# Retiming the layer-norm pieces inside the attention loop and reordering the PSUM bank ring of the projection products

A Trainium2 kernel in raw Bass, reviewed for correctness before it was run.

## The reference

~~~python
import numpy as np
import jax
import jax.numpy as jnp
def _softmax(x, axis=-1):
    return jax.nn.softmax(x, axis=axis)
def _gelu(x):
    return jax.nn.gelu(x, approximate=True)
def _silu(x):
    return jax.nn.silu(x)
def _sigmoid(x):
    return jax.nn.sigmoid(x)
def _layernorm(x, axis=-1, eps=1e-05):
    m = jnp.mean(x, axis=axis, keepdims=True)
    v = jnp.var(x, axis=axis, keepdims=True)
    return (x - m) / jnp.sqrt(v + eps)
def _scatter_add(tgt, idx, src, axis=0):
    return tgt.at[idx].add(src)
def _segment_sum(src, seg, n):
    return jax.ops.segment_sum(src, seg, n)
kernel_name = 'mk_hybrid_d1_jaxref_r4_dce767'
def setup_inputs(seed: int=0):
    np.random.seed(seed)
    _w = jnp.asarray
    def _L0_attn_a_setup():
        import jax, jax.numpy as jnp
        import numpy as np
        B, L, D, H = (8, 1024, 256, 16)
        DK = D // H
        key = jax.random.key(seed)
        x = jax.random.normal(key, (B, L, D), dtype=jnp.float32)
        return {'x': x}
    _L0_attn_a_in = _L0_attn_a_setup()
    def _L0_attn_b_setup():
        import jax, jax.numpy as jnp
        import numpy as np
        import math
        B, T, C = (4, 512, 256)
        H, DQK, DV = (16, 64, 64)
        key = jax.random.key(seed)
        k1, k2, k3, k4, k5 = jax.random.split(key, 5)
        x_q = jax.random.normal(k1, (B, T, C), dtype=jnp.float32)
        w_q = jax.random.normal(k2, (H, DQK, C), dtype=jnp.float32) / math.sqrt(C)
        w_k = jax.random.normal(k3, (H, DQK, C), dtype=jnp.float32) / math.sqrt(C)
        w_v = jax.random.normal(k4, (H, DV, C), dtype=jnp.float32) / math.sqrt(C)
        w_o = jax.random.normal(k5, (DV * H, C), dtype=jnp.float32) / math.sqrt(C)
        return {'x_q': x_q, 'w_q': w_q, 'w_k': w_k, 'w_v': w_v, 'w_o': w_o}
    _L0_attn_b_in = _L0_attn_b_setup()
    def _L0_ffn_setup():
        import jax, jax.numpy as jnp
        import numpy as np
        NUM_EXPERTS = 8
        EXPERT_CAPACITY = 2.0
        DIM = 256
        HIDDEN_DIM = 1024
        key = jax.random.key(seed)
        k_x, k_g, k_w1, k_w2 = jax.random.split(key, 4)
        n, t, d, f, e = (8, 256, DIM, HIDDEN_DIM, NUM_EXPERTS)
        x = jax.random.normal(k_x, (n, t, d), dtype=jnp.float32)
        gate_w = jax.random.normal(k_g, (e, d), dtype=jnp.float32) * 0.02
        w1 = jax.random.normal(k_w1, (e, d, f), dtype=jnp.float32) * 0.02
        w2 = jax.random.normal(k_w2, (e, f, d), dtype=jnp.float32) * 0.02
        return {'x': x, 'gate_w': gate_w, 'w1': w1, 'w2': w2}
    _L0_ffn_in = _L0_ffn_setup()
    _d = {'L0_attn_a_x': _L0_attn_a_in['x'], 'L0_attn_b_w_q': _L0_attn_b_in['w_q'], 'L0_attn_b_w_k': _L0_attn_b_in['w_k'], 'L0_attn_b_w_v': _L0_attn_b_in['w_v'], 'L0_attn_b_w_o': _L0_attn_b_in['w_o'], 'L0_ffn_gate_w': _L0_ffn_in['gate_w'], 'L0_ffn_w1': _L0_ffn_in['w1'], 'L0_ffn_w2': _L0_ffn_in['w2']}
    _x0 = _d['L0_attn_a_x']
    _d['L0_attn_a_x'] = jax.random.normal(jax.random.fold_in(jax.random.key(seed), 1), (4, 1024, 256), dtype=_x0.dtype)
    del _x0
    return _d
def reference(L0_attn_a_x, L0_attn_b_w_q, L0_attn_b_w_k, L0_attn_b_w_v, L0_attn_b_w_o, L0_ffn_gate_w, L0_ffn_w1, L0_ffn_w2):
    def _L0_attn_a_ref(x):
        import jax, jax.numpy as jnp
        import numpy as np
        B, L, D, H = (8, 1024, 256, 16)
        DK = D // H
        Bx, Lx, Dx = x.shape
        xh = x.reshape(Bx, Lx, H, DK).transpose(0, 2, 1, 3)
        m = xh.mean(axis=(0, 1))
        angle = jnp.clip(m @ m.T, -jnp.pi, jnp.pi)
        logits = jnp.sin(angle * 0.5) ** 2
        attn = jax.nn.softmax(logits, axis=-1)
        out = jnp.einsum('ij,bhjd->bhid', attn, xh)
        return out.transpose(0, 2, 1, 3).reshape(Bx, Lx, Dx)
    def _L0_attn_b_ref(x_q, w_q, w_k, w_v, w_o):
        import jax, jax.numpy as jnp
        import numpy as np
        import math
        B, T, C = (4, 512, 256)
        H, DQK, DV = (16, 64, 64)
        q = jnp.einsum('ntc,hdc->nhtd', x_q, w_q)
        k = jnp.einsum('ntc,hdc->nhtd', x_q, w_k)
        v = jnp.einsum('ntc,hdc->nhtd', x_q, w_v)
        a = jnp.einsum('nhtd,nhsd->nhts', q, k) / math.sqrt(q.shape[3])
        t = a.shape[2]
        causal_forbidden = jnp.arange(t)[:, None] < jnp.arange(t)[None, :]
        a = jnp.where(causal_forbidden[None, None], -jnp.inf, a)
        a = jax.nn.softmax(a, axis=3)
        y = jnp.einsum('nhts,nhsd->nthd', a, v).reshape(a.shape[0], t, -1)
        return y @ w_o
    def _L0_ffn_ref(x, gate_w, w1, w2):
        import jax, jax.numpy as jnp
        import numpy as np
        NUM_EXPERTS = 8
        EXPERT_CAPACITY = 2.0
        DIM = 256
        HIDDEN_DIM = 1024
        n, t, d = x.shape
        e = gate_w.shape[0]
        k = int(EXPERT_CAPACITY * t / e)
        scores = jnp.einsum('ntd,ed->nte', x, gate_w)
        probs = jax.nn.softmax(scores, axis=-1)
        g, m = jax.lax.top_k(probs.transpose(0, 2, 1), k)
        batch_idx = jnp.arange(n)[:, None, None]
        xin = x[batch_idx, m]
        h = jnp.einsum('nekd,edf->nekf', xin, w1)
        h = jax.nn.gelu(h, approximate=False)
        h = jnp.einsum('nekf,efd->nekd', h, w2)
        out_tok = g[..., None] * h
        out = jnp.zeros((n, t, d), dtype=x.dtype).at[batch_idx, m].add(out_tok)
        return out
    x = L0_attn_a_x
    x = x + _L0_attn_a_ref(_layernorm(x, axis=-1))
    x = x + _L0_ffn_ref(_layernorm(x, axis=-1), L0_ffn_gate_w, L0_ffn_w1, L0_ffn_w2)
    x = x + _L0_attn_b_ref(_layernorm(x, axis=-1), L0_attn_b_w_q, L0_attn_b_w_k, L0_attn_b_w_v, L0_attn_b_w_o)
    x = x + _L0_ffn_ref(_layernorm(x, axis=-1), L0_ffn_gate_w, L0_ffn_w1, L0_ffn_w2)
    return x
_drawn_inputs = setup_inputs
def setup_inputs(seed=0):
    import zlib
    import numpy as np
    out = dict(_drawn_inputs(seed))
    spreads = {}
    factors = {}
    for name, (base, spread) in spreads.items():
        noise = np.random.default_rng([zlib.crc32(name.encode()), seed]).standard_normal(out[name].shape)
        drawn = base * np.exp(spread * noise) if base else spread * noise
        out[name] = jnp.asarray(drawn.astype(out[name].dtype))
    for name, factor in factors.items():
        out[name] = (out[name] * factor).astype(out[name].dtype)
    return out
~~~

## The kernel before

This version passed the check below.

Parts that the change does not touch are left out, as marked.

~~~python
from contextlib import ExitStack
import numpy as np
import concourse.bass as bass
from concourse import mybir
F32 = mybir.dt.float32
F32R = mybir.dt.float32r
BF16 = mybir.dt.bfloat16
I32 = mybir.dt.int32
U32 = mybir.dt.uint32
ALU = mybir.AluOpType
ACT = mybir.ActivationFunctionType
AX = mybir.AxisListType
P = 128
BANK = 512
EPS = 1e-5
NEG = -3.0e38
DMA = 16
ROW_STEPS = (
    ("max", ((4, 0),), 1), ("score", ((0, 0),), 2), ("max", ((5, 0),), 3), ("score", ((0, 1), (0, 3)), 0),
    ("max", ((5, 1), (1, 0)), 1), ("score", ((1, 0),), 2), ("max", ((6, 0),), 3), ("score", ((1, 1),), 0),
    ("max", ((7, 0),), 1), ("score", ((0, 2), (1, 6)), 2), ("max", ((7, 1),), 3), ("score", ((1, 2),), 0),
    ("score", ((1, 3),), 1), ("max", ((2, 0), (0, 0)), 2), ("score", ((1, 4),), 3), ("max", ((6, 1), (4, 1)), 0),
    ("score", ((1, 5), (1, 7)), 1), ("max", ((3, 0),), 2),
)
LAST_STEPS = tuple(("score", ((c, kt),), (4 * c + kt + 1) % 4) for c in range(2) for kt in range(4 * (c + 1)))
SHARED = ((0, 0),), ((0, 1), (0, 3)), ((0, 2), (1, 6)), ((1, 5), (1, 7))
# ... lines 27 to 42 left out
class Kernel:
    def __init__(self, nc, ctx, x, w_q, w_k, w_v, w_o, gate_w, w1, w2, out):
# ... lines 45 to 59 left out
        scratch = lambda name, shape: nc.dram_tensor(name, shape, F32, kind="Internal").ap()
# ... lines 61 to 63 left out
        self.psum = ctx.enter_context(nc.psum_tensor("psum", [P, 8 * BANK], F32))
# ... lines 65 to 70 left out
    def sem(self, name):
        return self.ctx.enter_context(self.nc.semaphore(name))
    def sbuf(self, stack, name, shape, dtype=F32):
        self.n_names += 1
        return stack.enter_context(self.nc.sbuf_tensor(f"{name}_{self.n_names}", shape, dtype))
    def semaphores(self):
        s, many = self.sem, lambda name, n: [self.sem(f"{name}{i}") for i in range(n)]
        B = self.B
# ... lines 79 to 140 left out
    def mix_tiles(self, st):
        c = lambda name, shape, dtype=F32: self.sbuf(st, name, shape, dtype)
        B, NBLK, D = self.B, self.NBLK, self.D
# ... lines 144 to 154 left out
    def route_tiles(self, st):
        t, sb = {}, lambda n, s, d=F32: self.sbuf(st, n, s, d)
        B, NBLK, D, E = self.B, self.NBLK, self.D, self.E
# ... lines 158 to 190 left out
    def expert_tiles(self, st, t, layer):
        sb = lambda n, s, d=F32: self.sbuf(st, n, s, d)
        weights = lambda name: sb(name, [P, 2, self.DT * self.F], F32R)
        rows = lambda: [sb("f_xg", [P, self.D]) for _ in range(8)]
        def inner():
            t["xhi"], t["xlo"] = sb("f_xhi", [P, self.DT, BANK], F32R), sb("f_xlo", [P, self.DT, BANK], F32R)
# ... lines 197 to 199 left out
        if layer:
# ... lines 201 to 206 left out
            t["wst"] = self.stage_tile(st)
            t["xg"] = rows()
            t["whi"] = [weights("f_whi")] + whi
        else:
# ... lines 211 to 214 left out
            sb("f_room", [P, 480 + 5 * self.L])
            t["xg"] = rows()
            t["whi"] = [weights("f_whi"), second[0]]
            t["wlo"] = [weights("f_wlo"), second[1]]
    def attention_tiles(self, st):
        t, sb = {}, lambda n, s, d=F32: self.sbuf(st, n, s, d)
        L, D, NBLK, DT, DH, NHP, KPC = self.L, self.D, self.NBLK, self.DT, self.DH, self.NHP, self.KPC
        t["heads"] = [None] * 2
        def heads(n):
            t["heads"][n] = {m: sb("t_" + m, [P, L], F32R) for m in ("khi", "klo", "qhi", "qlo")}
        early = t["early"] = {}
        t["xy"] = sb("t_xy", [P, NBLK, D])
        self.early_tiles(st, True, early)
        t["xhi"], t["xlo"] = sb("t_xThi", [P, DT, L], F32R), sb("t_xTlo", [P, DT, L], F32R)
        t["wq"] = [sb("t_wq", [P, 2, DT, P], F32R) for _ in range(2)]
# ... lines 230 to 267 left out
        sb("t_room", [P, 64])
        self.early_tiles(st, False, early)
        return t
    def early_tiles(self, st, room, t):
        L, E, NBLK, KPC = self.L, self.E, self.NBLK, self.KPC
        sb = lambda n, s, d=F32: self.sbuf(st, n, s, d)
        if room:
            with ExitStack() as late:
                lt = lambda n, s: self.sbuf(late, n, s)
                t["A"] = [lt("e_A", [P, NBLK, E, 16])[:] for _ in range(2)]
                t["hot"] = [lt("e_hot", [P, NBLK, E, 16])[:]] * 2
# ... lines 279 to 356 left out
    def sum_count(self, u, c, kt):
        before = (3 * self.KPC - 2) * u
        sums = [tile for tile in self.score_order(u) if tile[1] and not self.dve_sums(u, tile[0])]
        return before + sums.index((c, max(kt, 1))) + 1
    def dve_sums(self, u, c):
# ... lines 362 to 367 left out
class Program:
# ... lines 369 to 402 left out
    def run(self):
# ... lines 404 to 408 left out
        self.stage_f(0, self.stage_a(), first_unit)
        self.stage_f(1, units, iter(()))
        self.barrier()
    def norm(self, x, y, stats, mv, rstd, ready):
# ... lines 413 to 501 left out
    def route(self, r):
        k, layer, pair = self.k, r // 2, (2 * (r % 2), 2 * (r % 2) + 1)
        t = k.f[layer]
        if r:
            yield from self.route_scores(r, layer, pair, t)
        self.softmax_max(r, t)
        yield
# ... lines 509 to 512 left out
        for c in range(2):
            self.prob_transpose(r, c, t)
            if r or c:
                yield
        for n in range(len(k.SHIFTS)):
            self.count(r, n, t)
            yield
            self.digits(r, n, t)
            for _ in range(2 if r or n % 2 else 1):
                yield
        self.thresholds(r, t)
# ... lines 524 to 532 left out
        yield
        steps = lambda first, later: [None] * (later if r else first)
        for i in range(2):
            self.hot_digits(r, i, t)
            yield from steps(0, 2)
            self.hot_places(r, i, t)
            yield from steps(1, 2)
            if i:
                yield from steps(4, 0)
                self.table(r, 0, t)
                yield
            self.column(r, i, 0, t)
            yield from steps(0, 2)
            self.column(r, i, 1, t)
            yield from steps(0, 2)
        yield from steps(4, 2)
        self.table_move(r, 0, pair[0], t)
        self.table(r, 1, t)
        yield from steps(1, 3)
        self.table_move(r, 1, pair[1], t)
        yield
# ... lines 554 to 557 left out
    def route_scores(self, r, layer, pair, t):
# ... lines 559 to 564 left out
        for i, b in enumerate(pair):
            if layer == 1 and b < k.B - 1:
                continue
            if i == 0 or layer:
                for _ in range(12 if layer else 4):
                    yield
            xy = t["xy"][k.xy_slot(r, i)]
            self.norm_of[r, i] = self.runs
            yield from self.norm(xy, xy, t["stats"][i], t["mv"][i], t["rstd"][i], [(k.q_fx[i], DMA * ((r + 1) // 2))])
            self.route_store(r, i, b, t)
            yield
# ... lines 576 to 599 left out
    def experts(self, layer, routed, gathered, turned):
        k, t = self.k, self.k.f[layer]
        LAG, N, FT = 3, 2 * k.E, k.FT
        if not gathered:
            self.gather(layer, 0, t)
        for _ in self.weights_ahead:
            pass
        if not turned:
            self.xin(layer, 0, t)
        yield
        for n in range(N):
# ... lines 611 to 616 left out
            if layer and n == N - 1:
                yield from self.last_expert(layer, n, t)
                continue
            for f in range(FT + LAG):
# ... lines 621 to 638 left out
    def last_expert(self, layer, n, t):
        LAG, FT = 3, self.k.FT
# ... lines 641 to 655 left out
    def stage_f(self, layer, before, behind):
        k, t = self.k, self.k.f[layer]
        self.norm_of, self.routed, self.loaded, self.through = {}, -1, 0, 0
        self.turned = 0
        first, second = iter(()) if layer else self.route(0), self.route(2 * layer + 1)
        self.weights_ahead = self.first_weights(layer)
        self.route_ring = [6, 7]
        gathered = turned = False
        self.route_uses = 1
        for ready in before:
            pump(first)
            if ready == "weights":
                pump(self.weights_ahead)
            if ready == "gather" or layer == 0 and self.routed == 0 and not gathered:
                self.gather(layer, 0, t)
                gathered = True
            if ready == "xin":
                self.xin(layer, 0, t)
                turned = True
        for n, _ in enumerate(first):
            if n % 3 == 0 and self.loaded == 0:
                pump(self.weights_ahead)
        self.route_uses = 0
        def later():
            yield from second
            if layer == 0:
                while self.through < k.E:
                    yield
                self.first_rows()
                for _ in range(4):
                    yield
                self.norm_of["t", 0] = self.runs
                for _ in self.norm(k.t["xy"], k.t["xy"], t["stats"][0], t["mv"][0], t["rstd"][0], [(k.q_x, DMA)]):
                    for _ in range(4):
                        yield
            yield from behind
        later = later()
        def routed(r):
            while self.routed < r:
                next(later)
        for n, _ in enumerate(self.experts(layer, routed, gathered, turned)):
            pump(later)
        for _ in later:
            pass
    def attention(self):
        k, t = self.k, self.k.t
        B, NC, NHP, KPC, NBLK = k.B, k.NC, k.NHP, k.KPC, k.NBLK
        U = B * NHP
        extra, due = [], []
        early = t["early"]
        state = dict(values=None, stored=0, rows=iter(()), normal=0, scored=0, last=False, ended=False)
        maxima = k.max_parts()
        def paced(norm):
            for n, _ in enumerate(norm):
                yield
                if n == 4:
                    yield from [None] * 3
        def between(b):
            if b:
                while state["stored"] < NC * b:
                    yield
                yield
                yield
                self.norm_of["out", b - 1] = self.runs
                yield from paced(self.norm(t["xy"], t["xy"], t["stats"], t["mv"], t["rstd"],
                                           [(sem, DMA * b) for sem in k.q_xout]))
                state["normal"] = b
                yield
                self.rows_store(b - 1)
                yield
                yield
                while state["scored"] < min(b, 2):
                    yield
            if b + 1 < B:
                self.t_load(b + 1)
                yield from [None] * 4
                self.norm_of["t", b + 1] = self.runs
                yield from paced(self.norm(t["xy"], t["xy"], t["stats"], t["mv"], t["rstd"], [(k.q_x, DMA * (2 + b))]))
        def prepare(b):
            self.v_load(b, 0)
            for _ in state["rows"]:
                pass
            for c in range(NC):
                for dt in range(2):
                    self.xt_block(b, c, dt)
                    yield
            state["values"] = project_values(b)
        def project_values(b):
            for g in range(NHP // 2):
                if g + 1 < NHP // 2:
                    self.v_load(b, g + 1)
                for n in range(NBLK // 2):
                    self.v_product(b, g, n)
                    yield
        def value_pieces(hp):
            return 4 if hp == 0 else 2 if hp < NHP - 1 else 0
        def project(u, *parts):
            for j in parts:
                self.qk_product(u, j)
                self.qk_low(u, j)
                yield
        def output(b, c):
            for n in range(KPC):
                self.out_product(b, c, n)
                self.out_add(b, c, n)
                if n == KPC - 1:
                    state["stored"] += 1
                yield
        def pieces(n):
            while n and extra:
                try:
                    next(extra[0])
                    n -= 1
                    yield
                except StopIteration:
                    extra.pop(0)
        def normalize(u, c):
            self.divide(u, c)
            self.sum_rows(u, c)
            self.turn_rows(u, c)
            if u % NHP == NHP - 1:
                b = u // NHP
                if b < B - 1:
                    self.out_load(b, c)
                due.append(output(b, c))
        def ready():
            extra.extend(due)
            due.clear()
# ... lines 784 to 796 left out
        def column_halves(u):
            last = u + 1 == U
            if last:
                normalize(u - 1, 1)
                self.scale_rows(u - 1, 1)
            for c, kt in k.key_tiles():
                self.weigh(u, c, kt)
                if (c, kt) == (0, KPC - 1):
                    if last:
                        normalize(u, 0)
                    self.scale_rows(u, 0)
                yield
            if last:
                normalize(u, 1)
                self.scale_rows(u, 1)
            else:
                self.fold(u, 1)
        def full_array(u):
            if u + 2 < U:
                if (u + 2) % NHP == 0:
                    yield from prepare((u + 2) // NHP)
                yield from project(u + 2, 0, 2)
                self.fold(u, 0)
                yield from project(u + 2, 1, 3)
            else:
                pump(state["route"])
                self.fold(u, 0)
            if u:
                normalize(u - 1, 1)
            self.max_rows(u + 1)
            for _ in range(value_pieces((u + 1) % NHP)):
                next(state["values"])
                yield
            ready()
            yield from pieces(NC * KPC)
            normalize(u, 0)
        def route():
            for b in range(2):
                while state["normal"] <= b:
                    yield
                for n in range(0, NBLK, 2):
# ... lines 838 to 840 left out
                    yield
                state["scored"] = b + 1
            self.softmax_max(2, early)
            yield
# ... lines 845 to 863 left out
            yield
            while not state["last"]:
                yield
            for i in range(2):
                self.hot_digits(2, i, early)
                yield
                self.hot_places(2, i, early)
                yield
                for c in range(2):
                    self.column(2, i, c, early)
                    yield
                if i == 0:
                    self.table(2, 0, early)
                    yield
            self.table_move(2, 0, 0, early)
            yield
            self.table(2, 1, early)
            yield
            self.table_move(2, 1, 1, early)
            while not state["ended"]:
                yield
            for b in range(2):
                self.indices(2, b, b, early)
            self.routed = 2
        def first_unit():
            self.work_ring = [6, 7]
            self.attention_constants()
            self.qk_load(0)
            yield from prepare(0)
            self.qk_load(1)
            while self.turned < 2 * k.E - 2:
                yield
            self.score_constants()
            yield from project(0, 0, 2, 1, 3)
            for n, c in maxima:
                self.first_max(n, c)
                self.first_part(n, c)
                yield
                if self.turned == 2 * k.E - 1:
                    self.work_ring = [6, 7, 0, 1]
            self.out_weights()
            self.max_rows(0)
            for _ in range(4):
                next(state["values"])
                yield
        def units():
            self.work_ring = [6, 7, 2, 3, 0, 1, 4, 5]
            state["route"] = route()
            for _ in project(1, 0, 2, 1, 3):
                pass
            self.fold_constants()
            for u in range(U - 1):
                if u % NHP == 0:
                    state["rows"] = between(u // NHP)
                if u + 2 < U:
                    self.qk_load(u + 2)
                for _ in row_halves(u):
                    pass
                for n, _ in enumerate(full_array(u)):
                    pump(state["rows"])
                    if state["scored"] < 2 or n < 4:
                        pump(state["route"])
                state["last"] = u >= U - 3
                for n, _ in enumerate(column_halves(u)):
                    if n % 2 == 0 and n < 10 and u == U - 2 or n % 3 == 0 and u < U - 2:
                        pump(state["route"] if state["last"] else state["rows"])
            yield from last_unit(U - 1)
            state["ended"] = True
            for _ in state["route"]:
                yield
            ready()
            yield "gather"
            for _ in range(3):
                yield from pieces(1)
                yield "weights"
            yield from pieces(1)
            yield "weights"
            yield from pieces(2)
            yield "xin"
            yield from pieces(2)
            self.values_done()
        def last_unit(u):
            for c in range(NC):
                self.out_load(B - 1, c)
            yield "weights"
            for _ in row_halves(u):
                yield
            for n in range(4):
                if n < 2:
                    pump(state["route"])
                yield "weights"
            for n, _ in enumerate(column_halves(u)):
                yield "weights" if n % 4 == 3 else None
            self.work_ring = [2, 3, 4, 5, 7]
        return first_unit(), units()
class TensorE(Program):
    def __init__(self, k, engine):
        super().__init__(k, engine)
        self.uses, self.paired = [0] * 8, [0] * 4
        self.work = 0
    def take(self, key, bank):
        k = self.k
        if self.uses[bank]:
            self.wait_ge(k.drained[bank], self.uses[bank])
        if self.paired[bank // 2]:
            self.wait_ge(k.drained[bank | 1], self.paired[bank // 2])
        self.uses[bank] += 1
        k.where[key] = bank, self.uses[bank]
        return bank
    def take_pair(self, keys, pair):
        k, odd = self.k, 2 * pair + 1
        for bank in (odd - 1, odd):
# ... lines 976 to 987 left out
    def work_bank(self):
        self.work += 1
        return self.work_ring[(self.work - 1) % len(self.work_ring)]
    def wait_drained(self, key):
        bank, n = self.k.where[key]
# ... lines 993 to 1015 left out
    def head_sums(self, b):
        k, pe = self.k, self.e
        for c in range(2):
# ... lines 1019 to 1021 left out
            for n in range(4 * c, 4 * c + 4):
# ... lines 1023 to 1030 left out
                for h in range(k.DT):
                    m = pe.matmul(k.bank[bank][:, (n % 4) * P:(n % 4 + 1) * P], k.ay[:, n, b, h * P:(h + 1) * P],
                                  k.ident[:], start=(b == 0 and n % 4 == 0 and h == 0),
                                  stop=(b == k.B - 1 and h == k.DT - 1), skip_group_check=True)
            if b == k.B - 1:
                m.then_inc(k.filled[bank], 1)
    def mean(self):
        k, pe = self.k, self.e
        self.wait_ge(k.d_sel, 5)
        for c in range(2):
            b = self.take(("mT", c), 2 + c)
            self.wait_drained(("mean", c))
            pe.matmul(k.bank[b], k.sel[:], k.msum[:, c * BANK:(c + 1) * BANK],
                      start=True, stop=True).then_inc(k.filled[b], 1)
    def angle(self, n):
        k, pe = self.k, self.e
        for c in range(2):
            b = self.take(("angle", n, c), (2 + 2 * n + c) % 6)
            self.wait_drained(("mT", 0))
            if c or n >= k.NBLK // 2:
                self.wait_drained(("mT", 1))
            rows = slice(32 * ((2 * n + c) % 4), 32 * ((2 * n + c) % 4) + k.DK)
            pe.matmul(k.bank[b], k.mT[rows, n * P:(n + 1) * P], k.mT[rows, c * BANK:(c + 1) * BANK],
                      start=True, stop=True).then_inc(k.filled[b], 1)
    def mix_product(self, c, i, j):
        k, pe = self.k, self.e
# ... lines 1057 to 1078 left out
    def mixed_gate(self, i, t):
# ... lines 1080 to 1087 left out
        for s in range(2):
            for dt in range(k.DT):
                m = pe.matmul(sc[:, s, i, :], yT[:, s, dt, :], t["gateT"][:, dt, 0:k.E], start=(dt == 0),
                              stop=(dt == k.DT - 1), skip_group_check=True)
        m.then_inc(k.filled[b] if i == k.NBLK - 1 else k.pe_mixed, 1)
    def row_transpose(self, r, i, c, dt, t):
# ... lines 1094 to 1106 left out
    def gate_product(self, r, i, t):
# ... lines 1108 to 1114 left out
        for dt in range(k.DT):
            rows = t["yT"][:, dt, :].rearrange("p (h g l) -> p h g l", h=2, l=P)
            for g in range(4):
                m = pe.matmul(k.bank[b][32 * g:32 * (g + 1), 0:2 * P], t["gateT"][:, dt, :], rows[:, :, g, :],
                              start=(dt == 0), stop=(dt == k.DT - 1), skip_group_check=True)
        m.then_inc(k.filled[b], 1)
    def gate_turn(self, r, i, t):
# ... lines 1122 to 1138 left out
    def row_scores(self, b, n, t):
        k, pe = self.k, self.e
        bank = self.take(("scored", b, n), self.work_bank())
        self.wait_drained(("gate", 0))
        self.wait_drained(("turn", b, n))
# ... lines 1144 to 1161 left out
    def rank(self, r, t):
        k, pe = self.k, self.e
        NBLK, E = k.NBLK, k.E
        cb, tb = self.take(("rank", r), self.route_bank(r)), self.take(("total", r), self.route_bank(r))
        NV = 4 * NBLK * E
# ... lines 1167 to 1170 left out
        pe.matmul(k.bank[cb][:, 0:NV], k.upto_b[:], t["ge"][:].rearrange("p g b n e -> p (g b n e)"),
                  start=True, stop=False, skip_group_check=True)
        for n in range(NBLK - 1):
            m = pe.matmul(cu[:, :, n + 1:, :], k.ones_b[:], spread(ge[:, :, n, :], 2, NBLK - 1 - n),
                          start=False, stop=(n == NBLK - 2), skip_group_check=True)
        m.then_inc(k.filled[cb], 1)
        for n in range(NBLK):
            m = pe.matmul(tot, k.ones_b[:], t["ge"][:, 0, :, n, :], start=(n == 0), stop=(n == NBLK - 1))
        m.then_inc(k.filled[tb], 1)
    def table(self, r, i, t):
# ... lines 1181 to 1185 left out
        C = t["C"][i]
# ... lines 1187 to 1201 left out
    def up(self, layer, n, f, t):
        k, pe = self.k, self.e
        N = 2 * k.E * layer + n
# ... lines 1205 to 1218 left out
    def down(self, layer, n, f, t):
        k, pe = self.k, self.e
        D, FT = k.D, k.FT
        N = 2 * k.E * layer + n
# ... lines 1223 to 1231 left out
        for j in range(4):
            out = k.bank[4 + j // 2][:, (j % 2) * D:(j % 2 + 1) * D]
            js = slice(j * P, (j + 1) * P)
            for a, (h, w) in enumerate(((hhi, w2h), (hhi, w2l), (hlo, w2h))):
                m = pe.matmul(out, h[:, js], w[:, f, :], start=(f == 0 and a == 0 and j % 2 == 0),
                              stop=(f == FT - 1 and a == 2), skip_group_check=True)
            if f == FT - 1 and j % 2:
                m.then_inc(k.filled[4 + j // 2], 1)
        if f < FT - 1:
            m.then_inc(k.pe_down, 1)
    def down_rows(self, layer, n, f, js, t):
        k, pe = self.k, self.e
        D, FT = k.D, k.FT
        N = 2 * k.E * layer + n
# ... lines 1246 to 1254 left out
        for j in js:
            out, rows = k.bank[bank][:, (j % 2) * D:(j % 2 + 1) * D], slice(j * P, (j + 1) * P)
            for a, (h, w) in enumerate(((t["hhi"][f], w2h), (t["hhi"][f], w2l), (t["hlo"][f], w2h))):
                m = pe.matmul(out, h[:, rows], w[:, f, :], start=(f == 0 and a == 0 and j == js[0]),
                              stop=(f == FT - 1 and a == 2), skip_group_check=True)
        if f == FT - 1:
            m.then_inc(k.filled[bank], 1)
# ... lines 1262 to 1282 left out
    def v_product(self, b, g, n):
        k, pe, t = self.k, self.e, self.k.t
        DH = k.DH
# ... lines 1286 to 1295 left out
    def first_max(self, n, c):
# ... lines 1297 to 1299 left out
        for i, bank in enumerate(banks):
            hd = k.head_rows(i)
            pe.matmul(k.bank[bank][:, 0:w], heads["qhi"][hd, n * P:(n + 1) * P], heads["khi"][hd, c * BANK:c * BANK + w],
                      start=True, stop=True).then_inc(k.filled[bank], 1)
    def row_max(self, u, group, pair):
        k, pe, heads = self.k, self.e, self.k.t["heads"][u % 2]
# ... lines 1306 to 1308 left out
        for n, c in group:
            w = k.max_width(n, c)
            for i, bank in enumerate((odd - 1, odd)):
                hd = k.head_rows(i)
                m = pe.matmul(k.bank[bank][:, q:q + w], heads["qhi"][hd, n * P:(n + 1) * P],
                              heads["khi"][hd, c * BANK:c * BANK + w], start=(q == 0), stop=True, skip_group_check=True)
            q += w
        m.then_inc(k.filled[odd], 1)
    def max_rows(self, u):
        k, pe, t = self.k, self.e, self.k.t
        bank = self.take(("rows", u), self.work_bank())
        self.wait_ge(k.t_const_d, 3)
        for n in range(k.NBLK):
# ... lines 1322 to 1327 left out
    def scores(self, u, group, pair):
        k, pe, t = self.k, self.e, self.k.t
        heads = t["heads"][u % 2]
        if (0, 0) in group:
# ... lines 1332 to 1334 left out
            for j in range(2 * k.NC):
                self.wait_drained(("qk", u, j))
            self.wait_drained(("rows", u))
        odd = self.take_pair([("st", u, *tile) for tile in group], pair)
        neg = t["neg"][:].rearrange("p n j -> p (n j)")
        products = ("khi", "qhi"), ("khi", "qlo"), ("klo", "qhi"), (None, None)
        for a, (keys, queries) in enumerate(products):
            q = 0
            for c, kt in group:
                q0, qs, ks = self.score_slices(c, kt)
                w = BANK - q0
                for i, bank in enumerate((odd - 1, odd)):
                    hd = k.head_rows(i)
                    m = pe.matmul(k.bank[bank][:, q:q + w],
                                  heads[keys][hd, ks] if keys else k.ones[hd, :].bitcast(F32R),
                                  heads[queries][hd, qs] if keys else neg[hd, qs], start=(a == 0 and q == 0),
                                  stop=(a == 3), skip_group_check=True)
                q += w
        m.then_inc(k.filled[odd], 1)
    def weigh(self, u, c, kt):
        k, pe, t = self.k, self.e, self.k.t
        DH = k.DH
        q0, chunk, last = max(0, kt * P - c * BANK), 2 * u + c, k.KPC * (c + 1) - 1
        p = t["p"][c, kt]
        if kt == 0:
# ... lines 1360 to 1366 left out
        for i in range(2):
            vs = (u % 2) * 2 * DH + i * DH
            m = pe.matmul(k.bank[bank][i * DH:(i + 1) * DH, q0:BANK], v[:, kt, vs:vs + DH], p[:, i, :],
                          start=(kt == 0), stop=(kt == last), skip_group_check=True)
            if kt == last:
                m.then_inc(k.filled[bank] if i else k.pe_pv, 1)
            elif i:
                m.then_inc(k.pe_pv, 1)
    def divide(self, u, c):
        k, pe, t = self.k, self.e, self.k.t
        DH = k.DH
        if u < k.B * k.NHP - 1:
# ... lines 1379 to 1381 left out
            pe.matmul(k.bank[bank][:, 0:2 * BANK // 32], t["fold"][:].rearrange("p g r -> p (g r)"), t["parts"][c][:],
                      start=True, stop=True).then_inc(k.filled[bank], 1)
            return
        bank = self.take(("den", u, c), (4, 2)[c])
# ... lines 1386 to 1389 left out
        for i in range(2):
            m = pe.matmul(k.bank[bank][i * DH:(i + 1) * DH, :], k.ones[:, 0:DH], t["acc"][c][:, i, :],
                          start=True, stop=True, skip_group_check=True)
        m.then_inc(k.filled[bank], 1)
    def values_done(self):
# ... lines 1395 to 1440 left out
class ScalarE(Reader):
# ... lines 1442 to 1517 left out
    def row_turn(self, b, n, t):
        k, act = self.k, self.e
        if n or b:
            self.wait_filled(("scored", b, n - 2) if n else ("scored", b - 1, k.NBLK - 2))
        bank = self.wait_filled(("turn", b, n))
        act.copy(t["yT"][:].rearrange("p n k l -> p (n k l)"), k.bank[bank]).then_inc(k.drained[bank], 1)
# ... lines 1524 to 1534 left out
    def weight_high(self, layer, n, part, t):
# ... lines 1536 to 1540 left out
        elif layer:
            self.wait_attended(n or -1)
            if n == 0:
                self.wait_ge(k.d_fold.sem, k.d_fold.at(2 * (k.B * k.NHP - 2) + 1, "summed"))
# ... lines 1545 to 1564 left out
    def up(self, layer, n, f, t):
        k, act = self.k, self.e
        N = k.FT * (2 * k.E * layer + n) + f
# ... lines 1568 to 1571 left out
    def scatter(self, layer, n, j, t):
# ... lines 1573 to 1575 left out
        if n:
            last = 2 * ((n - 1) // k.E) + j // 2
            self.wait_ge(k.q_add[last][h], DMA * (k.E * layer + (n - 1) % k.E + 1))
        act.mul(t["yo"][j][:], k.bank[bank][:, h * k.D:(h + 1) * k.D],
                t["tab"][b][:, n % k.E, h, 1:2]).then_inc(k.drained[bank] if h else k.a_yo, 1)
# ... lines 1581 to 1625 left out
class VectorE(Reader):
# ... lines 1627 to 1638 left out
    def candidates(self, part):
# ... lines 1640 to 1642 left out
        if part == 0:
            self.wait_ge(k.d_const, 2)
            dve.tensor_tensor(k.change[:, 0:last], k.digit[:, 0:last], k.digit[:, 1:], ALU.bitwise_xor)
            dve.tensor_copy(k.change[:, last:], k.digit[:, last:]).then_inc(k.d_const, 1)
            for n in range(last):
                m = dve.tensor_scalar(ints[:, n], k.lanes[:], k.SHIFTS[n], k.OVER[n], ALU.logical_shift_left,
# ... lines 1649 to 1674 left out
    def norm_scale(self, run, stats, mv, rstd):
# ... lines 1676 to 1681 left out
        self.wait_ge(k.d_norm.sem, k.d_norm.at(run, "aggr"))
        dve.tensor_scalar(rstd[:, 0:nb], mv[:, 0:nb, 1], EPS, None, ALU.add).then_inc(k.d_norm.sem, 1)
    def norm_rows(self, run, i, x, y, mv, rstd):
        k, dve = self.k, self.e
# ... lines 1686 to 1698 left out
    def first_stats(self, b):
# ... lines 1700 to 1711 left out
        self.wait_ge(sem, k.d_first.at(0, ("aggr", b)))
        dve.tensor_scalar(k.a_rstd[:, b, 0:nb], k.a_mv[:, b, :, 1], EPS, None, ALU.add).then_inc(sem, 1)
    def shift(self, b):
        k, dve, nb = self.k, self.e, self.k.NBLK
# ... lines 1716 to 1755 left out
    def mixed_norm(self, i):
# ... lines 1757 to 1766 left out
        self.wait_ge(sem, k.d_mixed.at(i, "aggr"))
        dve.tensor_scalar(k.b_rstd[:, i, :], k.b_mv[:, i, :, 1], EPS, None, ALU.add).then_inc(sem, 1)
    def mixed_rows(self, i, t):
        k, dve = self.k, self.e
# ... lines 1771 to 1793 left out
    def softmax_max(self, r, t):
# ... lines 1795 to 1797 left out
        if r == 2:
            for b in range(2):
                for n in range(0, k.NBLK, 2):
                    self.wait_drained(("scored", b, n))
            sc, taken = v16(t["sc"][:]), k.d_scd
        else:
# ... lines 1804 to 1828 left out
    def row_scores(self, b, n, t):
        k, dve = self.k, self.e
        bank = self.wait_filled(("scored", b, n))
        dve.tensor_copy(t["sc"][:, b, n:n + 2, :],
                        k.bank[bank][:, 0:2 * k.E].rearrange("p (n e) -> p n e", e=k.E)).then_inc(k.drained[bank], 1)
# ... lines 1834 to 1852 left out
    def digits(self, r, n, t):
# ... lines 1854 to 1856 left out
        self.after(r, ("cnt", n))
        dve.tensor_scalar(t["ind"][:], t["cnt"][:], k.CAP - 0.5, None, ALU.is_ge).then_inc(k.d_route.sem, 1)
        self.after(r, ("ind", n))
        dve.transpose(t["turned"][:], t["ind"][:].to_broadcast([P, 32])).then_inc(k.d_route.sem, 1)
# ... lines 1861 to 1880 left out
    def positions(self, r, t):
        k, dve = self.k, self.e
        NBLK, E = k.NBLK, k.E
# ... lines 1884 to 1902 left out
        self.after(r, "pos")
        dve.tensor_scalar(t["key"][:], t["pos"][:], -1.0, None, ALU.add).then_inc(sem, 1)
        self.after(r, "key")
        dve.tensor_scalar(t["hi4"][:], t["key"][:], 4, None, ALU.arith_shift_right).then_inc(sem, 1)
        dve.tensor_scalar(t["lo4"][:], t["key"][:], 15, None, ALU.bitwise_and).then_inc(sem, 1)
    def hot_digits(self, r, i, t):
        k, dve = self.k, self.e
# ... lines 1910 to 1923 left out
    def column(self, r, i, c, t):
        k, dve = self.k, self.e
        C = t["C"][i]
# ... lines 1927 to 1947 left out
    def indices(self, r, i, b, t):
# ... lines 1949 to 1951 left out
        dve.tensor_copy(t["idx"][b][:], tab[:, :, :, 0]).then_inc(k.d_route.sem, 1)
        dve.tensor_scalar(t["row"][b][:], tab[:, :, :, 0], float(b * k.L), None, ALU.add).then_inc(k.d_route.sem, 1)
    def weight_split(self, layer, n, part, t):
        k, dve = self.k, self.e
# ... lines 1956 to 1969 left out
    def xin(self, layer, n, t):
        k, dve = self.k, self.e
        N = 2 * k.E * layer + n
# ... lines 1973 to 1981 left out
    def up(self, layer, n, f, t):
        k, dve = self.k, self.e
        N = 2 * k.E * layer + n
# ... lines 1985 to 2037 left out
    def part_max(self, u, group, pair):
        k, dve, t = self.k, self.e, self.k.t
        if group == ROW_STEPS[0][1]:
            self.wait_filled(("rows", u - 1))
        odd = self.wait_filled(("max", u, *group[0]))
        n, c = group[0]
# ... lines 2044 to 2060 left out
    def max_rows(self, u):
        k, dve, t = self.k, self.e, self.k.t
        bank = self.wait_filled(("rows", u))
        self.wait_ge(k.t_const_d, 3)
        if u:
# ... lines 2066 to 2128 left out
class GpSimd(Reader):
# ... lines 2130 to 2232 left out
    def scatter(self, layer, n, j, t):
# ... lines 2234 to 2247 left out
        pool.indirect_dma_start(
            out=(k.out if layer else k.res)[:, :],
            out_offset=bass.IndirectOffsetOnAxis(ap=t["row"][b][:, e, h:h + 1], axis=0),
            in_=t["yo"][j][:], in_offset=None, compute_op=ALU.add).then_inc(k.q_add[b][h], DMA)
    def attention_constants(self):
        k, pool, t = self.k, self.e, self.k.t
# ... lines 2254 to 2285 left out
    def scale_rows(self, u, c):
# ... lines 2287 to 2290 left out
        elif u == 0:
            for n in range(2, k.B):
                for h in range(2):
                    self.wait_ge(k.q_add[n][h], DMA * k.E)
        self.wait_ge(k.d_den.sem, k.d_den.at(chunk, "rows"))
        self.wait_drained(("pv", u, c))
        pool.tensor_tensor(t["yT"][c][:, hp, :], t["pvs"][chunk % 2][:], t["den"][c][:],
                           ALU.mult).then_inc(k.p_yt, 1)
class SyncE(Reader):
# ... lines 2300 to 2356 left out
    def mixed_store(self, t):
        k, sp = self.k, self.e
        for s in range(2):
            if s:
                self.wait_ge(k.a_mixed, k.NBLK)
            else:
                self.wait_ge(k.d_mixed.sem, k.d_mixed.at(k.NBLK - 1, "row"))
            sp.dma_start(self.blocks(k.normal[0][s]), t["xy"][k.xy_slot(0, s)][:]).then_inc(k.q_y[s], DMA)
    def route_store(self, r, i, b, t):
        k, sp = self.k, self.e
        self.wait_rows(self.norm_of[r, i])
        sp.dma_start(self.blocks(k.normal[r // 2][b]), t["xy"][k.xy_slot(r, i)][:]).then_inc(k.q_y[b], DMA)
    def table_move(self, r, i, b, t):
        k, sp = self.k, self.e
# ... lines 2371 to 2395 left out
    def rows_store(self, b):
        k, sp = self.k, self.e
        self.wait_rows(self.norm_of["out", b])
        sp.dma_start(self.blocks(k.normal[1][b]), k.t["xy"][:]).then_inc(k.q_y[b], DMA)
    def out_weights(self):
        k, sp = self.k, self.e
# ... lines 2402 to 2456 left out
NAMES = ["L0_attn_a_x", "L0_attn_b_w_q", "L0_attn_b_w_k", "L0_attn_b_w_v", "L0_attn_b_w_o",
         "L0_ffn_gate_w", "L0_ffn_w1", "L0_ffn_w2"]
def kernel(**inputs):
# ... lines 2460 to 2463 left out
    args = [nc.dram_tensor("in_" + n, a.shape, mybir.dt.from_np(a.dtype), kind="ExternalInput").ap()
            for n, a in arrays.items()]
    out = nc.dram_tensor("out", arrays[NAMES[0]].shape, F32, kind="ExternalOutput").ap()
# ... lines 2467 to 2470 left out
~~~

## The change

The attention stage interleaves two row normalisations per batch with the head-pair loop. This version holds each normalisation after its fifth piece until the last quarter of a unit's weighted-value products, so that the row scaling lands where the exponentials of that unit are already issued. Two more pumps per unit, at pieces 10 and 11, carry the normalisation forward there, and `prepare` opens the gate when it must finish the rows. The work ring of PSUM banks is rearranged so that banks 6 and 7 fill only two of its 38 entries.

~~~diff
--- before.py
+++ after.py
@@ -702,15 +702,15 @@
         B, NC, NHP, KPC, NBLK = k.B, k.NC, k.NHP, k.KPC, k.NBLK
         U = B * NHP
         extra, due = [], []
         early = t["early"]
-        state = dict(values=None, stored=0, rows=iter(()), normal=0, scored=0, last=False, ended=False)
+        state = dict(values=None, stored=0, rows=iter(()), normal=0, scored=0, last=False, ended=False, late=False)
         maxima = k.max_parts()
         def paced(norm):
             for n, _ in enumerate(norm):
                 yield
-                if n == 4:
-                    yield from [None] * 3
+                while n == 4 and not state["late"]:
+                    yield
         def between(b):
             if b:
                 while state["stored"] < NC * b:
                     yield
@@ -732,10 +732,12 @@
                 self.norm_of["t", b + 1] = self.runs
                 yield from paced(self.norm(t["xy"], t["xy"], t["stats"], t["mv"], t["rstd"], [(k.q_x, DMA * (2 + b))]))
         def prepare(b):
             self.v_load(b, 0)
+            state["late"] = True
             for _ in state["rows"]:
                 pass
+            state["late"] = False
             for c in range(NC):
                 for dt in range(2):
                     self.xt_block(b, c, dt)
                     yield
@@ -906,9 +908,9 @@
             for _ in range(4):
                 next(state["values"])
                 yield
         def units():
-            self.work_ring = [6, 7, 2, 3, 0, 1, 4, 5]
+            self.work_ring = [6, 7] + 6 * [2, 3, 0, 1, 4, 5]
             state["route"] = route()
             for _ in project(1, 0, 2, 1, 3):
                 pass
             self.fold_constants()
@@ -924,10 +926,12 @@
                     if state["scored"] < 2 or n < 4:
                         pump(state["route"])
                 state["last"] = u >= U - 3
                 for n, _ in enumerate(column_halves(u)):
-                    if n % 2 == 0 and n < 10 and u == U - 2 or n % 3 == 0 and u < U - 2:
+                    state["late"] = n > 8
+                    if n % 2 == 0 and n < 10 and u == U - 2 or (n % 3 == 0 or n > 8 and not state["last"]) and u < U - 2:
                         pump(state["route"] if state["last"] else state["rows"])
+                state["late"] = False
             yield from last_unit(U - 1)
             state["ended"] = True
             for _ in state["route"]:
                 yield
~~~

## The check

The check is the build for the chip, then a run in the instruction-level simulator with its race detector on. The run must end, and the outputs must be finite and agree with the reference within bounds. The ways it can end:

A. it passes
B. a data race: two accesses to the same memory (SBUF, PSUM or DRAM) that nothing orders, a PSUM bank conflict among them
C. a semaphore race: a wait that different increments can meet, or an increment or clear that is not ordered with a wait and can change what the wait sees
D. deadlock or hang: instructions wait on each other for ever, whether the build finds the cycle, the simulator stops, or the run times out
E. NaN or inf turns up in an output or on the way
F. wrong values: finite, but they differ from the reference by more than the check allows
G. a read of memory that was never written or still holds another tile's data, or an access out of bounds
H. the build refuses the kernel: no space, an operand or instruction that the hardware rules do not allow, or a check of the builder such as low-precision accumulation
I. the chip stops the program with an error

## The review, before the run

**Gate termination, traced with U=32, NHP=8, NC=2.** `column_halves` has 4+8=12 pieces, so `n > 8` opens the gate at n=9, 10 and 11. All three are pumped for u<29.
- Batch 0: `t_load(1)` goes out at u=0. Norm piece 4 comes at column n=6, and the gate opens at n=9.
- Batch 1: `stored` reaches 2 on the last of the 14 steps of `full_array(8)`. Norm pieces 0 to 4 fall at column n=3, 6, 9, 10, 11. The norm then idles until u=9, n=9.
- If the norm has about 13 pieces, `normal=1` comes near the end of `full_array(10)`, and `scored=1` at u=11 or 12. The "t" norm passes its gate around u=12 or 13.
- `prepare(2)` drains `rows` at u=14 with `late` True, so `while n == 4 and not state["late"]` cannot spin there.

**Another spin in that drain** is `while state["scored"] < min(b, 2)`. It needs `scored` ≥ 1 by u=14 and ≥ 2 by u=22. The trace gives about u=12 and u=20, so the margin is about two units.

Batch 3 has no later drain. It passes its gate at u=25 and finishes around u=27, before `last` turns the column pumps over to `route`.

**Engine consistency.** Every engine replays one schedule from its own `state`. Norm pieces keep their order, and `d_norm.at(run, ...)` is indexed by run rather than by position. A wait inside a norm therefore still names the same or an earlier piece. `rows_store` still follows all norm pieces and `wait_rows`.

**Row buffer `t["xy"]`.** The sequence is unchanged: output rows, norm, store, scoring transposes, `t_load`, norm, `xt_block`. The `scored` guard still precedes `t_load(b + 1)`, and `prepare` still exhausts `rows` before `xt_block`.

**Work ring.** The place in the ring becomes `self.work` mod 38. `take` is independent of the ring: it waits `drained[bank]` for `uses[bank]` and `drained[bank | 1]` for `paired`. Consumers find their bank through `k.where`. The Trainium skill's PSUM page says two engines on one bank and quadrant collide; the filled/drained chain excludes that between TensorE and a bank's readers for any bank choice.

**Reuse after six takes instead of eight** is dangerous only if a work bank is drained at a later schedule step than its reuse. The visible row scores and row maxima drain in the method paired with the product. `row_halves` also cycles all four bank pairs every unit. No normalisation piece appears to take a PSUM bank, so the extra pumps inside open `weigh` accumulations add no `take`.

**Least trusted place: the alignment of `route()`.** After `last` it receives exactly 4 pumps at u=29, 1 in `full_array(30)`, 5 in the columns of u=30, and 2 in `last_unit`. That puts `table(2, 0)` and `table(2, 1)` outside open value accumulations.
- The later `normal` moves `scored=2` back about two pumps, within u=19.
- About 40 pumps then remain before the columns of u=29: four for each of u=20 to 29. The hidden steps are two transposes, the digit passes, thresholds and ranking; ten passes of two steps make roughly 26. The wait on `last` absorbs the slip.
- If the margin were smaller, a table product could meet an open bank and deadlock. A rank product split from its drain across a unit boundary could do the same. Neither is visible, but hidden lines cover both.

**Sums and numerics.** No operand, dtype, shape or accumulation flag changes. The row scaling may move relative to the exponentials; the ScalarE page of the skill describes table-set switching as a time cost, with loads placed by the compiler.

**Races and semaphores.** Orders that held only through a particular bank's reuse could weaken with a new phase. The per-unit cycle through all pairs re-synchronises PE, ACT and DVE. No increment value changes, and q_x, q_y and q_xout keep their per-batch counts.

Chances: A 0.74, B 0.06, C 0.03, D 0.12, E 0.01, F 0.02, G 0.01, H 0.01, I 0.00.

Forecast: A

## The result

The version passed the check. It also gave the right result on a Trainium2 chip.

## An earlier try

An earlier version of this change deadlocked:

~~~text
DeadlockException: Deadlock detected!
simulate(): machine quiescent with 26 timeline(s) still parked — deadlock:
  core 0 I-11269: parked on DeviceAcquire { device: Engine { engine: PE, component: WAIT_STAGE }, role: OTHER, parts: DeviceParts { mask: 65535, mode: 0 } }
  core 0 I-11269: parked on SemWait { wait: SyncWait { sync_type: semaphore, id: 113, ant_name: Some("bank_drained5"), wait_mode: sem_ge_imm, wait_value: Some(209), wait_reg: None }, receive_overhead_ns: 29 }
  core 0 I-11270: parked on DeviceAcquire { device: Engine { engine: PE, component: WAIT_STAGE }, role: OTHER, parts: DeviceParts { mask: 65535, mode: 0 } }
  core 0 I-11271: parked on DeviceAcquire { device: Engine { engine: PE, component: WAIT_STAGE }, role: OTHER, parts: DeviceParts { mask: 65535, mode: 0 } }
  core 0 I-11272: parked on DeviceAcquire { device: Engine { engine: PE, component: WAIT_STAGE }, role: OTHER, parts: DeviceParts { mask: 65535, mode: 0 } }
  core 0 I-11273: parked on DeviceAcquire { device: Engine { engine: PE, component: WAIT_STAGE }, role: OTHER, parts: DeviceParts { mask: 65535, mode: 0 } }
[cut]
~~~

From that version to this one:

~~~diff
--- before.py
+++ after.py
@@ -922,19 +922,19 @@
                 for _ in row_halves(u):
                     pass
                 for n, _ in enumerate(full_array(u)):
                     pump(state["rows"])
                     if state["scored"] < 2 or n < 4:
                         pump(state["route"])
                 state["last"] = u >= U - 3
                 for n, _ in enumerate(column_halves(u)):
                     state["late"] = n > 8
-                    if n % 2 == 0 and n < 10 and u == U - 2 or (n % 3 == 0 or n > 8) and u < U - 2:
+                    if n % 2 == 0 and n < 10 and u == U - 2 or (n % 3 == 0 or n > 8 and not state["last"]) and u < U - 2:
                         pump(state["route"] if state["last"] else state["rows"])
                 state["late"] = False
             yield from last_unit(U - 1)
             state["ended"] = True
             for _ in state["route"]:
                 yield
             ready()
             yield "gather"
             for _ in range(3):
~~~

## Which parts matter

Each of these was run through the same check:

- the change without its part at lines 706 to 706 (from `state = dict(values=None, stored=0, rows=iter(()), normal=0, scored=0,`) of the kernel before: passed the check
- the change without its part at lines 711 to 712 (from `if n == 4:`) of the kernel before: passed the check
- the change without its part at lines 736 to 738 (from `for _ in state["rows"]:`) of the kernel before: passed the check

## Why

**The extra pumps and the route's tail.** This is the place where the earlier try broke, and one clause separates the two versions. The earlier condition was `(n % 3 == 0 or n > 8) and u < U - 2`; this version has `(n % 3 == 0 or n > 8 and not state["last"]) and u < U - 2`. With U = 32, `last` turns true at u = 29, and `u < U - 2` stops at 29. Only u = 29 differs: the earlier try pumped six times there (n = 0, 3, 6, 9, 10, 11), this version four times.

At u = 29 the pump serves `state["route"]`, not `state["rows"]`. Suppose the route already waits at `while not state["last"]`, as the code before `last` seems to intend. The count in this version is then:
- u = 29 columns, 4 pumps: `hot_digits`, `hot_places` and both `column` calls for i = 0.
- `full_array(30)`, 1 pump from its `else` branch: `table(2, 0)`. By then all twelve `weigh` pieces of u = 29 are emitted.
- u = 30 columns, 5 pumps (n = 0, 2, 4, 6, 8): the four pieces for i = 1, then `table_move(2, 0, 0, early)`.
- `last_unit`, 2 pumps between its row and column pieces: `table(2, 1)`, then the second move.

Both table products therefore fall outside a value accumulation. Two more pumps at u = 29 move `table(2, 0)` to n = 10 of u = 29 and `table(2, 1)` to n = 6 of u = 30, each in the middle of `column_halves`.

The log of that try shows PE parked on `bank_drained5` at 209.

The log does not name the product. `take` can also wait on that semaphore for bank 4, through `k.drained[bank | 1]`. The bank choices of `weigh` and `table` are left out. That the two extra route pumps cause the deadlock follows from the two runs; the exact product does not.

For u < 29 the extra pumps advance `rows`. Its visible pieces are norms, loads and stores, and none shows a PSUM take.

**The gate.** `while n == 4 and not state["late"]` could spin for ever inside `for _ in state["rows"]`, since nothing else is pumped there. `prepare` sets `late` first. The run without that part also passed, although every column loop ends with `late` False. So in each of `prepare(1)` to `prepare(3)`, at u = 6, 14 and 22, the norm was already past its gate. The guard is insurance here.

Leaving out the gate and keeping the three fixed yields also passed, so the gate is a matter of placement and not of correctness. Leaving out the initial `late=False` passed because `prepare(0)` in `first_unit` writes the key before `between` is first created in `units`.

**The scored wait.** `while state["scored"] < min(b, 2)` in the same drain would also spin at build time if the route were too late. The runs end, so it was satisfied by u = 14 and u = 22. How much margin remains depends on the length of `norm` and on the route's steps, parts of which are left out.

**The bank ring.** The list of 38 entries changes which bank a work product gets. The order of accesses to one bank does not rest on the ring: `take` waits for `k.drained[bank]` at `self.uses[bank]`, adds the pair's wait, and records the bank in `k.where`, where readers look it up. A reuse could still hang if its drain lay behind it in program order; the passing run shows that it does not. The old ring with the new gate and pumps was not run.

## On a chip

The version gave the right result on a chip, so little stays open about its values. The Trainium skill's page "PSUM — Partial Sum Buffer" says that the chip neither arbitrates nor stalls when two engines meet in one bank and quadrant, so safety there rests on the waits in the code, the drained and filled ones among them, rather than on the timing of one run. Whether the moved norm pieces save time is supported by nothing shown.

## The review in hindsight

The forecast was right. The deciding step was the count "exactly 4 pumps at u=29, 1 in `full_array(30)`, 5 in the columns of u=30, and 2 in `last_unit`". The review named that alignment as the least trusted place and said "a table product could meet an open bank and deadlock"; the earlier try, with six pumps at u = 29, did deadlock on a bank wait.

Two points need a note. The gate was closed with "`late` True, so ... cannot spin there", which is right, but the review's own trace already had the norm past the gate; the run without that part confirms that it was past the gate by the drain, not the exact units. The "about 13 pieces" and "roughly 26" hidden steps were estimates, as "about" and "roughly" say, and no printed line settles them.

## What to carry to other kernels

When one pump line serves different generators at different trips, count the pumps of each generator on the trips where the selection switches; here two extra pumps on a single trip separated a deadlock from a pass. For any piece that takes a PSUM bank, check that the drain its take waits for does not need an instruction that the same engine issues after the take, and check its place again after every change of pacing. A wait on a flag inside a generator that another routine drains to the end needs that flag set, or the generator already past it, before the drain starts.
